# A change to a kernel

A Trainium2 kernel in Tile. Each change is traced through the code before it is run; then its result is given, and at the end why.

## The inputs

From the reference program:

~~~python
kernel_name = 'mk_decoder_postln_d4_seqx_r8_d4c26f'
~~~

The reference program's inputs, by name, type and shape:

~~~text
x: float32 [64, 64, 256]
ctx_2048: float32 [64, 64, 256]
mask_1xSxS2_ff0: float32 [1, 64, 64]
L0_attn_q_w: float32 [256, 256]
L0_attn_q_b: float32 [256]
L0_attn_k_w: float32 [16, 256]
L0_attn_k_b: float32 [16]
L0_attn_v_w: float32 [16, 256]
L0_attn_v_b: float32 [16]
L0_attn_o_w: float32 [256, 256]
L0_attn_o_b: float32 [256]
L0_ffn_wq_gate: int32 [704, 256]
L0_ffn_s_gate: float32 [704]
L0_ffn_wq_up: int32 [704, 256]
L0_ffn_s_up: float32 [704]
L0_ffn_wq_down: int32 [256, 704]
L0_ffn_s_down: float32 [256]
L1_attn_Wq: float32 [256, 2048]
L1_attn_bq: float32 [2048]
L1_attn_Wk: float32 [256, 128]
L1_attn_bk: float32 [128]
L1_attn_Wv: float32 [256, 128]
L1_attn_bv: float32 [128]
L1_attn_Wo: float32 [2048, 256]
L1_attn_bo: float32 [256]
L1_xattn_gamma: float32 []
L1_ffn_W_g: float32 [1024, 256]
L1_ffn_W_u: float32 [1024, 256]
L1_ffn_W_d: float32 [256, 1024]
L2_attn_w_qkv: float32 [768, 256]
L2_attn_w_swiglu: float32 [2048, 256]
L2_attn_w_out: float32 [256, 1024]
L2_xattn_w: float32 [256]
L2_xattn_u: float32 [256]
L2_ffn_weight: bfloat16 [256, 256]
L2_ffn_bias: bfloat16 [256]
L3_attn_Wq: float32 [256, 2048]
L3_attn_Wk: float32 [256, 2048]
L3_attn_Wv: float32 [256, 2048]
L3_attn_Wproj: float32 [2048, 256]
L3_attn_q_rms_w: float32 [128]
L3_attn_k_rms_w: float32 [128]
L3_attn_subln_w: float32 [128]
L3_xattn_Wq: float32 [256, 2048]
L3_xattn_bq: float32 [2048]
L3_xattn_Wk: float32 [256, 512]
L3_xattn_bk: float32 [512]
L3_xattn_Wv: float32 [256, 512]
L3_xattn_bv: float32 [512]
L3_xattn_Wo: float32 [2048, 256]
L3_xattn_qn_w: float32 [128]
L3_xattn_kn_w: float32 [128]
L3_ffn_w_fc: float32 [1024, 256]
L3_ffn_w_proj: float32 [256, 1024]
~~~

## The kernel

This version passes the check below. Parts that the changes do not touch are left out, as marked.

~~~python
import math
from contextlib import ExitStack
from types import SimpleNamespace
import concourse.bass as bass
import concourse.tile as tile
from concourse import bass_isa, mybir
from concourse.masks import make_identity
from concourse._compat import with_exitstack
F32 = mybir.dt.float32
BF16 = mybir.dt.bfloat16
FP8 = mybir.dt.float8e4
I32 = mybir.dt.int32
# ... lines 13 to 16 left out
P = 128
# ... lines 18 to 20 left out
NTOK = TG * P
# ... lines 22 to 26 left out
class Linear:
    def __init__(self, dec, shared):
# ... lines 29 to 33 left out
        dec.load(self.bias, dec.ins["l2_fb"].broadcast_to([P, D]))
# ... lines 35 to 38 left out
        nc.vector.tensor_scalar(self.wq, w, rws, None, ALU.mult, saturate=False)
        self.cols = dec.small(dec.n_groups, "xmax", bufs=1)
    def all_max(self, col, tag):
# ... lines 42 to 45 left out
        nc.vector.reciprocal(r, m)
        return m, r
    def largest(self, g):
        self.nc.vector.tensor_reduce(
            self.cols[:, g : g + 1], self.dec.X[g], AX.XY, ALU.max, apply_absolute_value=True
        )
# ... lines 52 to 58 left out
    def parts(self, g, pool, bank):
# ... lines 60 to 63 left out
        def quantized():
            st["xq"] = pool.tile([P, 2, NTOK], FP8, tag="xq8", name="xq8", bufs=1)
            for c in range(2):
                nc.vector.tensor_scalar(st["xq"][:, c, :], st["ps"][c], self.rxs, None, ALU.mult, saturate=False)
        def tiles(t0):
# ... lines 69 to 77 left out
            nc.vector.tensor_tensor(y, y, self.bias.unsqueeze(1).broadcast_to([P, 2, D]), ALU.add)
            nc.vector.tensor_tensor(x[:, t0 : t0 + 2, :], y, x[:, t0 : t0 + 2, :], ALU.add)
        ends = dec.normalized_parts(x, x)
        return [turn, quantized, lambda: tiles(0), lambda: tiles(2), *ends]
    def first(self, pool, bank, fill):
# ... lines 83 to 85 left out
        fill(5)
        self.scales()
        xq = pool.tile([P, 2, NTOK], FP8, tag="xq8", name="xq8", bufs=1)
# ... lines 89 to 114 left out
        fill(2)
        for t in range(TG):
            rows(t)
class ContextRows:
    def __init__(self, dec):
        self.dec = dec
        tiles = [(g, t) for g in range(dec.n_groups) for t in range(TG)][3::2][:14]
        self.dram = {}
        for g, t in tiles:
            for i in range(2):
                self.dram[g, t, i] = dec.tc.dram_tile([P, 512], F32, name=f"l3x_kv{i}_{g}_{t}")
        self.units = list(self.dram)
        self.tiles = set(tiles)
    def load(self):
        self.w = self.dec.keys_values_weight("l3x_wkv0")
    def fill(self, n, pool, tag, bufs, banks, copy):
        dec = self.dec
        while n and self.units:
            n -= 1
            g, t, i = self.units.pop(0)
            ps = dec.bank("kv", bufs=banks)
            for c in range(2):
                dec.nc.tensor.matmul(
                    ps, dec.CT[g][:, c, t * P : (t + 1) * P], self.w[:, i, c, :], start=c == 0, stop=c == 1
                )
            out = pool.tile([P, 512], F32, tag=tag, name="kv", bufs=bufs)
            copy(out, ps)
            dec.nc.sync.dma_start(out=self.dram[g, t, i], in_=out)
class L1Ffn:
    EPS = 1e-8
    def __init__(self, dec, shared):
        self.dec, self.nc, self.shared, self.state = dec, dec.nc, shared, {}
        self.ident = shared.tile([P, P], BF16, tag="ident", name="ident")
        self.nc.vector.tensor_copy(self.ident, dec.ident)
    def load(self):
# ... lines 150 to 154 left out
        for w, out, name in zip(self.raw, self.out, names):
            n = dec.ins[name].shape[1]
            dec.load(w.rearrange("p (c n) -> p c n", n=n), dec.ins[name].rearrange("(c p) n -> p c n", p=P))
            self.signs.append(out.rearrange("p (c n) -> p c n", n=n))
# ... lines 159 to 170 left out
    def quantize(self, g, pool=None):
# ... lines 172 to 177 left out
        def statistics():
            st["mv"], st["rstd"] = dec.mean_rstd(x, TG, self.EPS)
# ... lines 180 to 184 left out
        def scales():
            nc.vector.tensor_reduce(am, work, AX.X, ALU.max, apply_absolute_value=True)
            nc.vector.reciprocal(s, am)
# ... lines 188 to 196 left out
        halves = lambda f: [lambda: f(0), lambda: f(2)]
        return [statistics, *halves(normalize), scales, *halves(rounded), clipped]
    def turn(self, g, banks, row_banks, pool=None):
# ... lines 200 to 206 left out
        xt = pool.tile([P, 2, NTOK], BF16, tag="xt", name="xt")
        nc.scalar.copy(xt, ps)
        ps = flat(row_banks)
        for t in range(TG):
            nc.tensor.matmul(
                ps[:, t * P : (t + 1) * P], am[:, t : t + 1].broadcast_to([P, P]), dec.ident, start=True, stop=True
            )
        rows = pool.tile([P, NTOK], F32, tag="rows", name="rows")
        nc.scalar.copy(rows, ps)
        self.state[g] = xt, rows, am
class Decoder:
    def __init__(self, ctx, tc, ins, out):
        self.ctx, self.tc, self.nc = ctx, tc, tc.nc
        self.ins, self.out = ins, out
        self.n_groups = ins["x"].shape[0] // NTOK
        self.turn = 0
    def pool(self, ctx, name, bufs=2, **kw):
# ... lines 224 to 232 left out
    def small(self, n, tag, bufs=6):
# ... lines 234 to 239 left out
    def transpose4(self, in_blocks, name):
        ps = self.bank(name, tag="tr", bufs=2)
        for j, blk in enumerate(in_blocks):
            self.nc.tensor.transpose(ps[:, j * P : (j + 1) * P], blk, self.ident)
        return ps
    def transposed(self, src, pool, tag, bufs=None):
        xt = pool.tile([P, 2, NTOK], F32, tag=tag, name=tag, bufs=bufs)
# ... lines 247 to 250 left out
    def mean_rstd(self, src, n_tiles, eps):
        nc = self.nc
        n = src.shape[-1]
        parts = (n + 511) // 512
        st = self.smallp.tile([P, n_tiles, 6 * parts], F32, tag="bnst", name="bnst", bufs=4)
        mv = self.smallp.tile([P, n_tiles, 2], F32, tag="bnmv", name="bnmv", bufs=4)
        for t in range(n_tiles):
            for i in range(parts):
# ... lines 259 to 271 left out
    def normalized(self, out, z):
        for part in self.normalized_parts(out, z):
            part()
    def normalized_parts(self, out, z):
        nc, st = self.nc, {}
        def statistics():
            mv, rstd = self.mean_rstd(z, TG, 1e-5)
            st["mv"], st["rstd"] = mv, rstd
        def apply():
            nb = self.small(TG, "nmr", bufs=4)
            rstd = st["rstd"]
            nc.vector.scalar_tensor_tensor(nb, st["mv"][:, :, 0], -1.0, rstd, ALU.mult, ALU.mult)
            for t in range(TG):
                nc.scalar.activation(
                    out[:, t, :], z[:, t, :], AF.Identity, bias=nb[:, t : t + 1], scale=rstd[:, t : t + 1]
                )
        return [statistics, apply]
    def softmax_rows(self, p, scores, n, scale, sums):
# ... lines 290 to 294 left out
        for i in range(n):
            nc.scalar.activation(
# ... lines 297 to 301 left out
                accum_out=sums[:, i : i + 1],
            )
    def pipeline(self, items, stages):
        state = {}
# ... lines 306 to 313 left out
        return self.ring.tile([P, WCOLS], dtype, tag="w", name=name)
# ... lines 315 to 324 left out
    def spread(self, pool, name, n, dtype=F32):
        t = pool.tile([P, n], dtype, tag=name, name=name)
        self.load(t, self.ins[name].broadcast_to([P, n]))
# ... lines 328 to 330 left out
    def run(self, layers):
# ... lines 332 to 335 left out
        self.ring = self.pool(ctx, "ring", 8)
        self.X, self.CT, self.cns, self.l3_rows = [], [], [], []
        for g in range(self.n_groups):
            self.X.append(self.xpool.tile([P, TG, D], F32, tag=f"x{g}", name=f"x{g}"))
            self.CT.append(self.xpool.tile([P, 2, NTOK], F32, tag=f"ct{g}", name=f"ct{g}"))
# ... lines 341 to 345 left out
        steps = [
# ... lines 347 to 349 left out
        for n in layers:
            with ExitStack() as lctx:
                self.psum = self.pool(lctx, f"psum{n}", 2, space=PSUM, reuse_waits="tile")
                steps[n](lctx)
        for g in range(self.n_groups):
            for t in range(TG):
                at = g * NTOK + t * P
                nc.sync.dma_start(out=self.out[at : at + P, :], in_=self.X[g][:, t, :])
    def load_rows(self, g):
        if g < self.n_groups:
            self.load(self.X[g], self.ins["x"][g * NTOK : (g + 1) * NTOK, :].rearrange("(t p) d -> p t d", p=P))
    def load_context(self, g):
        rows = slice(g * NTOK, (g + 1) * NTOK)
# ... lines 363 to 365 left out
        self.cns.append(self.cn[:, g % 2])
        self.load(self.cns[g], self.ins["ctx"][rows, :].rearrange("(t p) d -> p t d", p=P))
    def constants(self):
# ... lines 369 to 371 left out
        def keep(t, pattern, base, mult, fill):
            nc.gpsimd.affine_select(
                out=t, in_=t, pattern=pattern, compare_op=ALU.is_ge, fill=fill, base=base, channel_multiplier=mult
# ... lines 375 to 381 left out
        self.same = new(P, "same")
# ... lines 383 to 415 left out
    def group_end(self, state, g, x, z, parts=1):
# ... lines 417 to 419 left out
        def apply(ts):
            if ts[0] == 0:
                nc.vector.scalar_tensor_tensor(nb, mv[:, :, 0], -1.0, rstd, ALU.mult, ALU.mult)
            for i in ts:
                nc.scalar.activation(
                    x[:, i, :], z[:, i, :], AF.Identity, bias=nb[:, i : i + 1], scale=rstd[:, i : i + 1]
                )
        n = TG // parts
        return [lambda i=i: apply(range(i * n, i * n + n)) for i in range(parts)]
    def channel_attention(self, state, p_tile, vt_tile, z_tile, s_banks, o_bank):
# ... lines 430 to 454 left out
        def divided(g, t):
            p, sm = state[g, t]
            nc.vector.reciprocal(sm, sm)
            vt = vt_tile()
            src = self.CT[g][:, :, t * P : (t + 1) * P].rearrange("p e (b s) -> p b e s", b=2)
            sums = sm.rearrange("p (b e) -> p b e", b=2)
            for b in range(2):
                nc.gpsimd.tensor_tensor(
                    vt[:, b], src[:, b], sums[:, b].unsqueeze(2).broadcast_to([P, 2, S]), ALU.mult
# ... lines 464 to 474 left out
        return scores, divided, values
# ... lines 476 to 485 left out
    def l0_attn(self, ctx):
# ... lines 487 to 489 left out
        wk = ctx.enter_context(self.tc.tile_pool(name="l0a", bufs=2, reuse_waits="tile"))
# ... lines 491 to 494 left out
        nc.vector.tensor_copy(mask, self.causal64.unsqueeze(1).broadcast_to([P, 4, S]))
# ... lines 496 to 501 left out
        wide = lambda a: a.unsqueeze(2).broadcast_to([P, 16, S])
        groups, state = {}, {}
        def prepare(g):
            xt = wk.tile([P, 2, NTOK], F32, tag="xt", name="xt", bufs=1)
            qT = wk.tile([P, 2, NTOK], F32, tag="qT", name="qT")
            kbd = wk.tile([P, 2, NTOK], F32, tag="kbd", name="kbd")
# ... lines 508 to 520 left out
            def keys_values():
# ... lines 522 to 536 left out
                nc.vector.tensor_tensor(v, psv, vb.unsqueeze(1).broadcast_to([P, TG, 16]), ALU.add)
# ... lines 538 to 540 left out
            def queries(h):
                if h == 0:
                    nc.gpsimd.tensor_tensor(xb, self.X[g], ob.unsqueeze(1).broadcast_to([P, TG, D]), ALU.add)
# ... lines 544 to 553 left out
        def scores(g, t):
# ... lines 555 to 572 left out
            nc.vector.tensor_tensor(s, s4, mx4.unsqueeze(3).broadcast_to([P, 4, 4, S]), ALU.subtract)
# ... lines 574 to 576 left out
        def probabilities(s):
# ... lines 578 to 580 left out
            nc.vector.reciprocal(sm, sm)
            nc.gpsimd.tensor_tensor(s3, s3, wide(sm), ALU.mult)
        def turned(s):
            pts = []
            for h in range(2):
# ... lines 586 to 590 left out
                pts.append(pt)
# ... lines 592 to 610 left out
        def ended(g, t, ps):
            xb, z = groups[g][3:]
            self.tile_sum(groups, g, t, z, ps[:, :D], xb[:, t, :])
            if t == TG - 1:
                ends.extend(self.group_end(groups, g, self.X[g], z, 2))
        ends = []
        tiles = [(g, t) for g in range(self.n_groups) for t in range(TG)]
# ... lines 618 to 629 left out
        E = mybir.EngineType
        with self.tc.manual_schedule(engines={E.PE, E.Activation, E.DVE, E.Pool, E.SP}):
            for part in prepare(0):
                part()
            parts = []
            for i in range(n + TG + 2):
                behind = ends.pop(0) if ends else None
                if 4 <= i <= n + 3:
                    ended(*tiles[i - 4], state.pop((i - 4, "ps")))
                if i < n:
                    g, t = tiles[i]
                    if t == 0 and g + 1 < self.n_groups:
                        parts = prepare(g + 1)
# ... lines 643 to 651 left out
                if parts:
                    parts.pop(0)()
# ... lines 654 to 658 left out
                if behind:
                    behind()
# ... lines 661 to 666 left out
            for part in ends:
                part()
    def l0_both(self, ctx):
# ... lines 670 to 672 left out
        wk = ctx.enter_context(self.tc.tile_pool(name="l0b", bufs=2, reuse_waits="tile"))
        ws = []
        for name, sc_name, n, parts in (
# ... lines 676 to 678 left out
        ):
# ... lines 680 to 682 left out
            r3 = raw[:, : parts * n].rearrange("p (c n) -> p c n", c=parts)
            w3 = raw.bitcast(F32)[:, : parts * n].rearrange("p (c n) -> p c n", c=parts)
            self.load(r3[:, :full, :], ins[name][: full * P, :].rearrange("(c p) n -> p c n", p=P))
            blocks = [(slice(0, P), c) for c in range(full)]
            if full < parts:
                rest = slice(0, ins[name].shape[0] - full * P)
                self.load(r3[rest, full, :], ins[name][full * P :, :])
                blocks.append((rest, full))
# ... lines 691 to 694 left out
            ws.append(w3)
        wg, wu, wd = ws
        state, ends = {}, []
        scores, divided, values = self.channel_attention(
# ... lines 699 to 705 left out
        def turn(g):
            xt = wk.tile([P, 2, NTOK], F32, tag="xt", name="xt")
# ... lines 708 to 713 left out
        def hidden(g, i):
# ... lines 715 to 720 left out
            h = wk.tile([P, NTOK], F32, tag="hid", name="hid", bufs=4)
# ... lines 722 to 724 left out
        def down(g, i):
            h, n = state.pop((g, "h", i))
            if i == 0:
                state[g, "acc"] = [
                    self.psum.tile([P, 2, D], F32, tag="acc", name="acc", bufs=2) for _ in range(2)
# ... lines 730 to 742 left out
        units = [(g, i) for g in range(self.n_groups) for i in range(HC)]
        at = {HC * (g - 1) + t - (1 if g == 1 else 2): (g, t) for g in range(1, self.n_groups) for t in range(TG)}
        self.l1_weights()
        E = mybir.EngineType
        with self.tc.manual_schedule(engines={E.PE, E.Activation, E.DVE, E.Pool}):
            turn(0)
            for u in range(-1, len(units) + 2):
                behind = ends.pop(0) if ends else None
                if 0 <= u < len(units):
                    hidden(*units[u])
                if behind:
                    behind()
                if u - 1 in at:
                    divided(*at[u - 1])
                if u in at:
                    scores(*at[u])
                if u >= 0 and (u + 1) % HC == 0 and (u + 1) // HC < self.n_groups:
# ... lines 760 to 768 left out
            for part in ends:
                part()
    def l1_weights(self):
# ... lines 772 to 778 left out
        for i in range(2):
            r = self.weight(f"l1_wo{i}").rearrange("p (h n) -> p h n", h=8)
            self.load(r, ins["l1_wo"][i * 8 * DH : (i + 1) * 8 * DH, :].rearrange("(h p) n -> p h n", p=P))
            raw.append(r.rearrange("p h n -> p n h"))
# ... lines 783 to 785 left out
    def l1_output_weight(self, first):
        nc = self.nc
        wo, half, raw = self.l1w[2:]
        if first:
            nc.vector.tensor_reduce(wo, raw[0], AX.X, ALU.add)
            nc.vector.tensor_copy(self.l1_ident, self.ident)
            nc.vector.tensor_copy(
                self.l1_mask.rearrange("p (t n) -> p t n", t=TG), self.same.unsqueeze(1).broadcast_to([P, TG, P])
# ... lines 794 to 797 left out
    def l1_turn(self, g, bank):
        nc, xt = self.nc, self.l1_xt[:, g % 2]
        for c, copy in enumerate((nc.vector.tensor_copy, nc.scalar.copy)):
# ... lines 801 to 804 left out
    def l1_attn(self, ctx):
        nc = self.nc
        DH = 128
        wk = ctx.enter_context(self.tc.tile_pool(name="l1a", bufs=2, reuse_waits="tile"))
# ... lines 809 to 812 left out
        state, ends = {}, []
        def ring(name):
            return self.bank(name, tag="tr", bufs=3)
        def keys_values(g):
            xt = self.l1_xt[:, g % 2]
            for name, w_, b_ in (("kT", wkk, bk), ("vT", wvv, bv)):
                t_ = wk.tile([P, NTOK], F32, tag=name, name=name)
# ... lines 820 to 841 left out
        def turned(g):
# ... lines 843 to 848 left out
            nc.vector.reciprocal(sm, sm)
            xb = wk.tile([P, TG, D], F32, tag="xb", name="xb", bufs=3)
            nc.gpsimd.tensor_tensor(xb, self.X[g], bo.unsqueeze(1).broadcast_to([P, TG, D]), ALU.add)
            state[g, "pt"] = pt, xb
        def values(g):
            pt, xb = state.pop((g, "pt"))
            _, sm, v = state.pop(g)
# ... lines 856 to 858 left out
            ot = wk.tile([P, NTOK], F32, tag="ot", name="ot")
            nc.scalar.copy(ot, ps)
            state[g, "o"] = ot, sm, xb
        def output(g):
            ot, sm, xb = state.pop((g, "o"))
            pss = []
            for t in range(TG):
                if t % 2 == 0:
                    pss.append(self.psum.tile([P, 2, D], F32, tag="acc", name="o", bufs=2))
                nc.tensor.matmul(pss[-1][:, t % 2, :], ot[:, t * P : (t + 1) * P], wo, start=True, stop=True)
            state[g, "z"] = wk.tile([P, TG, D], F32, tag="z", name="z"), pss, sm, xb
        def sums(g, half):
# ... lines 871 to 884 left out
        n = self.n_groups
        E = mybir.EngineType
        with self.tc.manual_schedule(engines={E.PE, E.Activation, E.DVE, E.Pool}):
            for i in range(n + 4):
                behind = ends.pop(0) if ends else None
                if i + 1 < n:
                    self.l1_turn(i + 1, lambda: ring("xt"))
                if behind:
                    behind()
# ... lines 894 to 897 left out
                if i >= 4:
                    sums(i - 4, 1)
                if i < n:
                    keys_values(i)
                if 3 <= i <= n + 2:
                    output(i - 3)
                    sums(i - 3, 0)
                if 2 <= i <= n + 1:
                    values(i - 2)
            for part in ends:
                part()
    def l1_both(self, ctx):
        shared = self.pool(ctx, "l1b", 1)
        later, first = [], L1Ffn(self, shared)
        for body in (self.l1_xattn, self.l1_ffn):
            with ExitStack() as part:
                self.psum = self.pool(part, "psum_" + body.__name__, 2, space=PSUM, reuse_waits="tile")
                body(part, shared, later, first)
    def l1_xattn(self, ctx, shared, later, first):
        nc, ins = self.nc, self.ins
        wk = self.pool(ctx, "l1x", 2)
# ... lines 919 to 935 left out
        dram = lambda name, shape: [
            self.tc.dram_tile(shape, F32, name=f"l1x_{name}{g}") for g in range(self.n_groups)
        ]
        xd, rd, sd, qd = (dram(n, [NTOK, D]) for n in "xrsq")
# ... lines 940 to 942 left out
        state = {}
        def load(g, t):
# ... lines 945 to 947 left out
            for r in range(4):
                rows = slice(t * P + 32 * r, t * P + 32 * r + 32)
                part = slice(32 * r, 32 * r + 8)
                self.load(
                    cr[i][part],
                    ins["ctx"][g * NTOK + rows.start : g * NTOK + rows.stop, :].rearrange("(j d) c -> d j c", d=8),
                )
                self.load(xr[i][part], xd[g][rows, :].rearrange("(j d) c -> d j c", d=8))
            self.load(xr[i][8:P:32].rearrange("r j q -> r (j q)"), none)
        def scored(new, old, j, half):
            sqs, sks = [], []
            for k in range(2):
                if new is not None:
                    sqs.append(bank("sq"))
            for k in range(2):
                if old is not None:
                    sks.append(bank("sk"))
            group = lambda r: slice(32 * r, 32 * r + 32)
            ra, rb = 2 * half, 2 - 2 * half
            for n in range(2):
                part = slice(n * P, (n + 1) * P)
                for k, ps in enumerate(sqs):
                    x_, c_, rows = xr[new % NB], cr[new % NB], group(ra + k)
                    nc.tensor.matmul(ps[:, n, :], x_[rows, j, part], c_[rows, j, :], start=True, stop=True)
                for k, ps in enumerate(sks):
                    x_, c_, rows = xr[old % NB], cr[old % NB], group(rb + k)
                    nc.tensor.matmul(ps[:, n, :], c_[rows, j, part], x_[rows, j, :], start=True, stop=True)
            for k, ps in enumerate(sqs):
# ... lines 976 to 979 left out
            for k, ps in enumerate(sks):
# ... lines 981 to 1011 left out
        def store(i):
# ... lines 1013 to 1022 left out
            if t == TG - 1:
                sm = shared.tile([NH, D], F32, tag="sm", name="sm", bufs=2)
                self.load(sm, sd[g][:NH, :])
                later[:] = [
                    (4, lambda: inverted(g, sm)), (2, lambda: fetched(g)), (3, lambda: added(g)),
                    (2, lambda: normalized(g)),
# ... lines 1029 to 1031 left out
        def inverted(g, sm):
            nc.vector.reciprocal(sm, sm)
            nc.vector.tensor_scalar(sm, sm, gamma[:NH, 0:1], None, ALU.mult)
            nc.sync.dma_start(
                out=qd[g].rearrange("(h d) c -> h d c", d=8), in_=sm.unsqueeze(1).broadcast_to([NH, 8, D])
# ... lines 1037 to 1045 left out
        def normalized(g):
            z = state.pop((g, "z"))
            mv, rstd = self.mean_rstd(z, TG, 1e-5)
            for t in range(TG):
                nc.gpsimd.tensor_scalar(
                    self.X[g][:, t, :], z[:, t, :], mv[:, t, 0:1], rstd[:, t : t + 1], ALU.subtract, ALU.mult
                )
        tiles = [(g, t) for g in range(self.n_groups) for t in range(TG)]
# ... lines 1054 to 1056 left out
        engines = {mybir.EngineType.PE, mybir.EngineType.Activation, mybir.EngineType.DVE}
        before, turn, wait, units = None, None, 0, 0
        first.load()
        ahead = first.weights() + first.quantize(0) + [lambda: first.turn(0, bank("xt"), bank("rows"))]
        with self.tc.manual_schedule(engines=engines):
            for step in range(n + 2):
# ... lines 1063 to 1066 left out
                for j in range(4):
# ... lines 1068 to 1078 left out
                    if before is not None:
                        weighted(*before)
                    before = (old, j, es) if old is not None else None
# ... lines 1082 to 1084 left out
            weighted(*before)
    def quantized_rows(self, out, src, n_tiles, n, eps, work, levels):
# ... lines 1087 to 1094 left out
        nc.vector.reciprocal(s, am)
# ... lines 1096 to 1106 left out
    def l1_ffn(self, ctx, shared, later, first):
        nc = self.nc
        HC = 8
        wk = ctx.enter_context(self.tc.tile_pool(name="l1f", bufs=2, reuse_waits="tile"))
        wg, wu, wd = first.signs
        state = first.state
        def hidden(g, i):
            xt, rows, _ = state[g]
# ... lines 1115 to 1118 left out
            h = wk.tile([P, NTOK], F32, tag="hid", name="hid", bufs=5)
# ... lines 1120 to 1123 left out
        def down(g, i):
            h = state.pop((g, i))
            if i == 0:
                state[g, "acc"] = [
                    self.psum.tile([P, 2, D], F32, tag="acc", name="acc", bufs=2) for _ in range(2)
# ... lines 1129 to 1143 left out
        with self.tc.manual_schedule(engines={mybir.EngineType.PE}):
            units = [(g, i) for g in range(self.n_groups) for i in range(HC)]
            parts, wait = [], 0
            for n in range(len(units) + 2):
                if n < len(units):
                    g, i = units[n]
                    if i == 0 and g + 1 < self.n_groups:
                        parts = first.quantize(g + 1, wk)
# ... lines 1152 to 1154 left out
                if n < len(units):
                    for _ in range(2 if i < 3 else 1):
                        if parts:
                            parts.pop(0)()
                    if i == HC - 2 and g + 1 < self.n_groups:
# ... lines 1160 to 1164 left out
    def l2_l3(self, ctx):
        shared = self.pool(ctx, "l2s", 1)
        linear = Linear(self, shared)
        self.context = ContextRows(self)
        for body in (self.l2_mix, self.l3_attentions):
            with ExitStack() as part:
                self.psum = self.pool(part, "psum_" + body.__name__, 2, space=PSUM, reuse_waits="tile")
                body(part, linear)
    def l2_mix(self, ctx, linear):
        nc, ins = self.nc, self.ins
        EPS, HC, NB = 1.1920929e-07, 8, NTOK // S
        wk = self.pool(ctx, "l2m", 2)
# ... lines 1177 to 1179 left out
        for c in range(2):
            w = self.weight(f"l2_wsg{c}")
            self.load(w, ins["l2_wsg"][c * P : (c + 1) * P, :])
            wsg.append(w)
# ... lines 1184 to 1189 left out
        fill = lambda n: context.fill(n, wk, "hid", 4, 3, nc.scalar.copy)
        w, u = self.column("l2_w", 2), self.column("l2_u", 2)
        decay = wk.tile([P, 2, NB, S], F32, tag="decay", name="decay", bufs=1)
        for c in range(2):
            nc.vector.tensor_copy(decay[:, c], w[:, c : c + 1].unsqueeze(2).broadcast_to([P, NB, S]))
            nc.vector.memset(decay[:, c, :, 0:1], NEG_INF)
        state = {}
# ... lines 1197 to 1206 left out
        def start(g):
# ... lines 1208 to 1215 left out
            xt = wk.tile([P, 2, NTOK], F32, tag="xt", name="xt")
            for c in range(2):
                turned(x, xt[:, c, :], c)
            y = wk.tile([P, TG, D], F32, tag="y", name="y", bufs=1)
            state[g] = [xt, em, r, y]
        def qkv(g, t):
            xt, em, r, _ = state[g]
            pqk, pv = bank("qk"), bank("v")
            for ps, c0, n in ((pqk, 0, 512), (pv, 512, D)):
                for c in range(2):
                    nc.tensor.matmul(
                        ps[:, :n], xt[:, c, t * P : (t + 1) * P], wqkv[:, c, c0 : c0 + n], start=c == 0, stop=c == 1
                    )
            s2 = self.small(2, "ss2")
            for i in range(2):
                sq = wk.tile([P, D], F32, tag="sq", name="sq")
                nc.scalar.activation(sq, pqk[:, i * D : (i + 1) * D], AF.Square, accum_out=s2[:, i : i + 1])
            nc.vector.scalar_tensor_tensor(
                s2, s2, 1.0 / D, em[:, t : t + 1].broadcast_to([P, 2]), ALU.mult, ALU.add
            )
            nc.gpsimd.tensor_tensor(s2, s2, self.neg_half[:, :2], ALU.pow)
            eq = wk.tile([P, D], F32, tag="eq", name="eq", bufs=3)
            nc.scalar.activation(eq, pqk[:, :D], AF.Exp, scale=s2[:, 0:1])
            wv = wk.tile([P, 2, D], F32, tag="wv", name="wv")
            nc.scalar.activation(wv[:, 1, :], pqk[:, D:], AF.Exp, scale=s2[:, 1:2])
            nc.vector.scalar_tensor_tensor(wv[:, 0, :], pv[:, :D], r[:, t : t + 1], wv[:, 1, :], ALU.mult, ALU.mult)
            nc.gpsimd.tensor_scalar(eq, eq, 1.0, None, ALU.add)
            state[g, t] = eq, wv
        def mixed(g, t):
            eq, wv = state.pop((g, t))
            ps = bank("cum")
            nc.tensor.matmul(ps, self.tri, wv.rearrange("p i d -> p (i d)"), start=True, stop=True)
            nc.vector.scalar_tensor_tensor(eq, ps[:, D:], 1e-6, eq, ALU.add, ALU.mult)
            nc.vector.reciprocal(eq, eq)
            nc.vector.tensor_tensor(state[g][3][:, t, :], ps[:, :D], eq, ALU.mult)
        def outputs_turned(g):
            y = state.pop(g)[3]
            yt = wk.tile([P, 2, NTOK], F32, tag="yt", name="yt")
            for c in range(2):
                turned(y, yt[:, c, :], c)
            state[g, "yt"] = yt
        def hidden(g, i):
            yt = state[g, "yt"]
            pg, pu = self.bank("gate", bufs=3), self.bank("up", bufs=3)
            for ps, c0 in ((pg, 1024), (pu, 0)):
                for c in range(2):
                    nc.tensor.matmul(
                        ps, wsg[c][:, c0 + i * P : c0 + (i + 1) * P], yt[:, c, :], start=c == 0, stop=c == 1
                    )
            h = wk.tile([P, NTOK], F32, tag="hid", name="hid", bufs=4)
            nc.scalar.activation(h, pg, AF.Silu)
            nc.vector.tensor_tensor(h, h, pu, ALU.mult)
            state[g, "h", i] = h
        def down(g, i):
            h = state.pop((g, "h", i))
            if i == 0:
                state[g, "acc"] = [
                    self.psum.tile([P, 2, D], F32, tag="acc", name="acc", bufs=2) for _ in range(2)
                ]
            for t in range(TG):
                nc.tensor.matmul(
                    state[g, "acc"][t // 2][:, t % 2, :], h[:, t * P : (t + 1) * P], wout[:, i, :],
                    start=i == 0 and t % 2 == 0, stop=i == HC - 1, skip_group_check=True,
                )
            if i < HC - 1:
                return
            x, acc = self.X[g], state.pop((g, "acc"))
            z = wk.tile([P, TG, D], F32, tag="z", name="z")
            for t in range(TG):
                nc.vector.scalar_tensor_tensor(
                    z[:, t, :], x[:, t, :], 2.0, acc[t // 2][:, t % 2, :], ALU.mult, ALU.add
                )
            self.normalized(x, z)
        def recurrence(g):
            x, v = self.X[g], self.CT[g]
            last = g == self.n_groups - 1
            ks = {}
            if not last:
                k = wk.tile([P, 2, NTOK], F32, tag="k", name="k", bufs=1)
            y = wk.tile([P, 2, NTOK], F32, tag="yx", name="yx", bufs=1)
            halves = []
            for c in range(2):
                e = es[c]
                o = wk.tile([P, NTOK + 1], F32, tag="o", name="o", bufs=1)
                pq = wk.tile([P, 2, NTOK + 1], F32, tag="pq", name="pq", bufs=1)
                ev = wk.tile([P, 2, NTOK], F32, tag="ev", name="ev", bufs=1)
                def keys(c=c):
                    ks[c] = turned(x, None if last else k[:, c, :], c)
                def maximum(c=c, o=o):
                    nc.gpsimd.memset(o[:, 0:1], NEG_INF)
                    nc.vector.tensor_tensor_scan(
                        o[:, 1:], decay[:, c].rearrange("p b t -> p (b t)"), ks[c], 0.0, ALU.add, ALU.max
                    )
                def factors(c=c, o=o, e=e):
                    nc.vector.scalar_tensor_tensor(
                        e[:, 0, :], o[:, :NTOK], u[:, c : c + 1], ks[c], ALU.subtract, ALU.subtract
                    )
                    nc.vector.scalar_tensor_tensor(
                        e[:, 1, :], o[:, :NTOK], w[:, c : c + 1], ks[c], ALU.add, ALU.subtract
                    )
                    nc.vector.memset(e[:, 0:2, :].rearrange("p i (b t) -> p i b t", b=NB)[:, :, :, 0:1], NEG_INF)
                    nc.scalar.activation(e[:, 2:4, :], e[:, 0:2, :], AF.Relu)
                    if last:
                        nc.scalar.activation(e[:, 2:4, :], e[:, 2:4, :], AF.Exp, scale=-1.0)
                    nc.scalar.activation(e[:, 0:2, :], e[:, 0:2, :], AF.Relu, scale=-1.0)
                    rest = e[:, 0:2, :] if last else e
                    nc.scalar.activation(rest, rest, AF.Exp, scale=-1.0)
                def sums(c=c, e=e, ev=ev, pq=pq):
                    eng = nc.gpsimd if last and c == 1 else nc.vector
                    eng.tensor_tensor(
                        ev, e[:, 2:4, :], v[:, c, :].unsqueeze(1).broadcast_to([P, 2, NTOK]), ALU.mult
                    )
                    nc.gpsimd.memset(pq[:, :, 0:1], 0.0)
                    for i, add in enumerate((ev[:, 1, :], e[:, 3, :])):
                        nc.vector.tensor_tensor_scan(pq[:, i, 1:], e[:, 1, :], add, 0.0, ALU.mult, ALU.add)
                def outputs(c=c, e=e, ev=ev, pq=pq):
                    eng = nc.gpsimd if last and c == 0 else nc.vector
                    eng.tensor_tensor(
                        pq[:, :, :NTOK], pq[:, :, :NTOK], e[:, 0, :].unsqueeze(1).broadcast_to([P, 2, NTOK]), ALU.mult
                    )
                    eng.tensor_tensor(pq[:, 1, :NTOK], pq[:, 1, :NTOK], e[:, 2, :], ALU.add)
                    eng.tensor_tensor(pq[:, 0, :NTOK], pq[:, 0, :NTOK], ev[:, 0, :], ALU.add)
# ... lines 1338 to 1344 stand in the diff
                    ps = bank("yx")
                    for j in range(2):
                        for c in range(2):
                            at = (2 * i + j) * P
                            nc.tensor.transpose(
                                ps[:, j * D + c * P : j * D + (c + 1) * P], y[:, c, at : at + P], self.ident
                            )
# ... lines 1352 to 1365 stand in the diff
                mixed(g, t - 1)
            return [
# ... lines 1368 to 1376 stand in the diff
                if n < len(slots):
                    g, i = slots[n]
                    if i == 0:
                        parts = mixing(g + 1) if g + 1 < self.n_groups else []
                    hidden(g, i)
# ... lines 1382 to 1406 stand in the diff
        sq = wk.tile([P, 4, P], F32, tag="sq", name="sq")
        nc.scalar.activation(sq, p3, AF.Square)
        r = self.small(4, "hr" + tag)
        nc.vector.tensor_reduce(r, sq, AX.X, ALU.add)
        self.rsqrt(r, r, 1.0 / P, eps)
        nc.vector.tensor_tensor(out, p3, r.unsqueeze(2).broadcast_to([P, 4, P]), ALU.mult)
    def heads_transposed(self, wk, src, tag, scale=None, bufs=2):
        ps = self.transpose4([src[:, h, :] for h in range(4)], tag)
        out = wk.tile([P, 4, P], F32, tag=tag, name=tag, bufs=bufs)
        flat = out.rearrange("p h t -> p (h t)")
        if scale is None:
            self.copy(flat, ps)
        else:
            nc = self.nc
            nc.scalar.activation(flat, ps, AF.Copy, scale=scale)
        return out
    def project(self, ps, lhs, w, cols, bias=None):
        for c in range(2):
            self.nc.tensor.matmul(ps, lhs(c), w(c, cols), start=c == 0, stop=c == 1 and bias is None)
        if bias is not None:
            self.add_row(ps, bias)
    def head_probs(self, wk, qT, kT, bias, kv_shared):
        nc = self.nc
        ps = self.bank("s")
        for h in range(4):
            k = kT if kv_shared else kT[:, h, :]
            nc.tensor.matmul(ps[:, h * P : (h + 1) * P], qT[:, h, :], k, start=True, stop=True)
        s = wk.tile([P, 4, P], F32, tag="s", name="s")
        nc.vector.scalar_tensor_tensor(
            s, ps.rearrange("p (h i) -> p h i", h=4), 1.0 / math.sqrt(P), bias, ALU.mult, ALU.add
        )
        sm = self.small(4, "smh")
        self.softmax_rows(s, s, 4, 1.0, sm)
        nc.vector.reciprocal(sm, sm)
        return s, sm
    def head_values(self, wk, s, sm, v, kv_shared):
        nc = self.nc
        pt = self.heads_transposed(wk, s, "pt")
        ps = self.bank("pv")
        for h in range(4):
            vv = v if kv_shared else v[:, h, :]
            nc.tensor.matmul(ps[:, h * P : (h + 1) * P], pt[:, h, :], vv, start=True, stop=True)
        y = wk.tile([P, 4, P], F32, tag="y", name="y")
        nc.vector.tensor_tensor(
            y, ps.rearrange("p (h d) -> p h d", h=4), sm.unsqueeze(2).broadcast_to([P, 4, P]), ALU.mult
        )
        return y
    def head_output(self, acc, yt, w, hb):
        for h in range(4):
            n = 4 * hb + h
            self.nc.tensor.matmul(
                acc[:, :D], yt[:, h, :], w[n // 8][:, (n % 8) * D : (n % 8 + 1) * D], start=n == 0, stop=n == 15
            )
    def head_units(self):
        return [(g, t, hb) for g in range(self.n_groups) for t in range(TG) for hb in range(4)]
    def big_weight(self, name):
        ws = []
        for i in range(2):
            w = self.weight(f"{name}{i}")
            if self.ins[name].shape[0] == D:
                self.load(w, self.ins[name][i * P : (i + 1) * P, :])
            else:
                self.load(
                    w.rearrange("p (h n) -> p h n", n=D),
                    self.ins[name][i * 1024 : (i + 1) * 1024, :].rearrange("(h p) n -> p h n", p=P),
                )
            ws.append(w)
        return ws
    def keys_values_weight(self, name):
        w = self.weight(name).rearrange("p (i c n) -> p i c n", i=2, c=2)
        for i, n in enumerate(("l3x_wk", "l3x_wv")):
            self.load(w[:, i], self.ins[n].rearrange("(c p) n -> p c n", p=P))
        return w
    def distances(self, pool):
        nc = self.nc
        half = lambda b: slice(b * S, (b + 1) * S)
        dist = pool.tile([P, S], F32, tag="dist", name="dist", bufs=1)
        for b in range(2):
            nc.gpsimd.iota(
                dist[half(b)], pattern=[[1, S]], base=0, channel_multiplier=-1, allow_small_or_imprecise_dtypes=True
# ... lines 1487 to 1495 left out
    def l3_attentions(self, ctx, linear):
        wk = ctx.enter_context(self.tc.tile_pool(name="l3a", bufs=2, reuse_waits="tile"))
        steps = [(g, t, hb) for g in range(self.n_groups) for t in range(TG) for hb in range(2)]
        n = len(steps)
        none = lambda *a: None
        with self.tc.manual_schedule(engines={mybir.EngineType.PE}):
            one, two = self.l3_attn(wk, steps, linear), self.l3_xattn(wk, steps)
# ... lines 1503 to 1556 left out
    def l3_attn(self, wk, steps, linear):
        nc = self.nc
        EPS = 1e-5
        fill = lambda n: self.context.fill(n, wk, "q", 3, 2, nc.scalar.copy)
# ... lines 1561 to 1564 left out
        wide = lambda a, n: a.unsqueeze(2).broadcast_to([P, a.shape[1], n])
        xts, zs, state, accs = {}, {}, {}, {}
        def projected(i, w, u, tag, bufs):
            g, t, hb = steps[i]
# ... lines 1569 to 1605 left out
        def scores(i):
            hb = steps[i][2]
# ... lines 1608 to 1631 left out
        def values(i):
            pt, sm = state.pop((i, "pt")), state.pop((i, "s"))[1]
            pss = [self.bank("y", tag="y", bufs=2) for _ in range(2)]
# ... lines 1635 to 1645 left out
            for h2 in range(2):
# ... lines 1647 to 1650 left out
                ys.append(y)
# ... lines 1652 to 1661 left out
        def output(i):
            g, t, hb = steps[i]
# ... lines 1664 to 1678 left out
        def start(i):
            g, t, hb = steps[i]
            if (t, hb) == (0, 0):
                if g + 1 < self.n_groups:
                    ahead[:] = linear.parts(g + 1, wk, bank)
# ... lines 1684 to 1687 left out
        def end(i):
            g, t, hb = steps[i]
# ... lines 1690 to 1695 left out
            if (t, hb) == (TG - 1, 0) and g + 1 < self.n_groups:
                xts[g + 1] = self.transposed(self.X[g + 1], wk, "xt")
        ahead, bank = [], lambda name: self.bank(name, bufs=2)
        linear.first(wk, bank, fill)
        (wq, wkk), wv, wp = self.l3a_qk, self.big_weight("l3a_wv"), self.big_weight("l3a_wproj")
        bias = self.distances(wk)
        xts[0] = wk.tile([P, 2, NTOK], F32, tag="xt", name="xt")
# ... lines 1703 to 1706 left out
    def l3_xattn(self, wk, steps):
# ... lines 1708 to 1716 left out
        def load():
# ... lines 1718 to 1720 left out
            self.load(w.bq, ins["l3x_bq"].broadcast_to([P, WCOLS]))
        def load_biases():
            both_ = wk.tile([P, 2, 512], F32, tag="bias", name="biases", bufs=1)
            w.bk, w.bv = both_[:, 0], both_[:, 1]
            for t, name in ((w.bk, "l3x_bk"), (w.bv, "l3x_bv")):
                self.load(t, ins[name].broadcast_to([P, 512]))
# ... lines 1727 to 1729 left out
        xts, zs, tiles, state, context = {}, {}, {}, {}, self.context
# ... lines 1731 to 1735 left out
        def ready(i):
            return steps[i][:2] in context.tiles
        def loaded(i):
            for k, name in enumerate("kv"):
                t = wk.tile([P, 4, P], F32, tag=name, name=name, bufs=2)
                self.load(t.rearrange("p h d -> p (h d)"), context.dram[(*steps[i][:2], k)])
# ... lines 1742 to 1753 left out
        def query(i, u):
            g, t, hb = steps[i]
            if u == 0:
                state[i, "r"] = self.small(8, "hrq")
                if hb == 0:
# ... lines 1759 to 1764 left out
                    nc.gpsimd.tensor_tensor(k, k, r.unsqueeze(2).broadcast_to([P, 4, P]), ALU.mult)
# ... lines 1766 to 1772 left out
        def late(i):
            g, t, hb = steps[i]
# ... lines 1775 to 1785 left out
        def key_turned(i):
            g, t, hb = steps[i]
            if hb == 0:
                tiles[g, t, "k"] = self.heads_transposed(wk, state.pop((i, "k")), "kT", both, bufs=3)
        def scores(i):
            g, t, hb = steps[i]
# ... lines 1792 to 1799 left out
            wide = lambda a: a.unsqueeze(2).broadcast_to([P, 8, S])
            s = wk.tile([P, 8, S], F32, tag="s", name="s")
            nc.vector.tensor_tensor(s, ps.rearrange("p (h k) -> p h k", h=8), wide(r), ALU.mult)
            nc.vector.tensor_tensor(s, s, mask.unsqueeze(1).broadcast_to([P, 8, S]), ALU.add)
# ... lines 1804 to 1808 left out
            nc.vector.reciprocal(sm, sm)
# ... lines 1810 to 1817 left out
        def values(i):
            g, t, hb = steps[i]
            pt, (v, vs) = state.pop((i, "pt")), tiles[g, t, "v"]
            pss = [self.bank("y", tag="y", bufs=2) for _ in range(2)]
# ... lines 1822 to 1830 left out
            for h2 in range(2):
                yt = wk.tile([P, 4, P], F32, tag=("y", "yt")[h2], name="yt", bufs=2)
                self.copy(yt.rearrange("p j q -> p (j q)"), pss[h2])
                yts.append(yt)
            state[i, "yt"] = yts
        def output(i):
            g, t, hb = steps[i]
# ... lines 1838 to 1856 left out
        def end(i):
            g, t, hb = steps[i]
            if (t, hb) == (TG - 1, 0) and g + 1 < self.n_groups:
                rows(g + 1)
            if hb == 1 and i + 1 < len(steps) and ready(i + 1):
                loaded(i + 1)
            if len(steps) - i in (12, 8):
# ... lines 1864 to 1872 left out
    def ternary(self, name):
# ... lines 1874 to 1878 left out
        nc.vector.tensor_reduce(col, w, AX.X, ALU.add, apply_absolute_value=True)
# ... lines 1880 to 1884 left out
        for i in range(4):
            part = w[:, i * 512 : (i + 1) * 512]
            below = self.CT[3 + i // 2][:, i % 2, :]
            nc.gpsimd.tensor_scalar(below, part, thr[:, 1:2], None, ALU.is_lt)
            nc.vector.scalar_tensor_tensor(part, part, thr[:, 0:1], below, ALU.is_gt, ALU.subtract)
        return w.rearrange("p (c n) -> p c n", n=n), gam
    def l3_quantized(self, out, src, n):
        nc, st = self.nc, {}
        def statistics():
            mv, rstd = self.mean_rstd(src, n, 1e-6)
            nb = self.small(n, "nmr", bufs=4)
            nc.vector.scalar_tensor_tensor(nb, mv[:, :, 0], -1.0, rstd, ALU.mult, ALU.mult)
            st["nb"], st["rstd"] = nb, rstd
        def normalized(ts):
            for t in ts:
                nc.scalar.activation(
                    out[:, t, :], src[:, t, :], AF.Identity, bias=st["nb"][:, t : t + 1], scale=st["rstd"][:, t : t + 1]
                )
        def clipped():
# ... lines 1904 to 1906 left out
            nc.vector.reciprocal(s, am)
# ... lines 1908 to 1912 left out
        return [statistics, lambda: normalized(range(half)), lambda: normalized(range(half, n)), clipped]
    def l3_prepare(self, g):
        rows = self.CT[g].rearrange("p c n -> p (c n)").rearrange("p (t d) -> p t d", t=TG)
        self.l3_rows.append(rows)
        return self.l3_quantized(rows, self.X[g], TG)
    def l3_ffn(self, ctx):
# ... lines 1919 to 1923 left out
        wk = self.pool(ctx, "l3f", 2)
        groups, state = {}, {}
        def turn(g):
            xt = wk.tile([P, 2, NTOK], F32, tag="xt", name="xt")
# ... lines 1928 to 1931 left out
        def hidden(g, t):
# ... lines 1933 to 1943 left out
            for part in self.l3_quantized(hn, h, 1):
                part()
# ... lines 1946 to 1961 left out
        tiles = [(g, t) for g in range(self.n_groups) for t in range(TG)]
        n = len(tiles)
        with self.tc.manual_schedule(engines={mybir.EngineType.PE}):
            for g in range(len(self.l3_rows), AHEAD):
                for part in self.l3_prepare(g):
                    part()
            turn(0)
            parts = []
            for i in range(n + 2):
                if i >= 2:
                    ht = turned(state.pop(i - 2))
                if i < n:
                    g, t = tiles[i]
                    if t == 0 and g + AHEAD < self.n_groups:
                        parts += self.l3_prepare(g + AHEAD)
                    if t == TG - 1 and g + 1 < self.n_groups:
# ... lines 1978 to 1981 left out
                if parts:
                    parts.pop(0)()
# ... lines 1984 to 2065 left out
~~~

## The check

Each version is built for the chip and then run in the instruction-level simulator with its race detector on. The run must end, and the outputs must be finite and agree with the reference within bounds. A version can fail by a data race, a semaphore race, a deadlock, NaN or inf, wrong values, a read of memory that it has not written, or a refusal by the build. The simulator fills memory that was never written with NaN and refuses most reads of bytes that still belong to an earlier tile. Tile gives a tile its slot at its first write; tiles of one tag take their slots in the order in which the code first writes them, while other ready work may be reordered; a deadlock over slots is found when the kernel is built.

## Change 1, to the kernel above

~~~diff
--- before.py
+++ after.py
@@ -1338,7 +1338,7 @@
                 def divided(c=c, pq=pq):
                     nc.vector.reciprocal(pq[:, 1, :NTOK], pq[:, 1, :NTOK])
                     nc.vector.tensor_tensor(y[:, c, :], pq[:, 0, :NTOK], pq[:, 1, :NTOK], ALU.mult)
-                halves.append(([keys], [maximum, factors], [sums, outputs], [divided]))
+                halves.append(([keys], [maximum, factors], [sums, outputs, divided]))
             def finish():
                 z = wk.tile([P, TG, D], F32, tag="z", name="z")
                 for i in range(2):
@@ -1352,14 +1352,9 @@
                     nc.vector.tensor_tensor(
                         z[:, 2 * i : 2 * i + 2, :], ps.rearrange("p (t d) -> p t d", t=2), x[:, 2 * i : 2 * i + 2, :], ALU.add
                     )
-                self.normalized(x, z)
-                linear.largest(g)
-            if not last:
-                halves = [(a, b, c + d) for a, b, c, d in halves]
+                return [*self.normalized_parts(x, z), lambda: linear.largest(g)]
             steps = [part for parts in zip(*halves) for half in parts for part in half]
-            if last:
-                steps[-2:] = steps[:-3:-1]
-            return steps + [lambda: None, finish]
+            return steps, finish
         def mixing(g):
             def two(t):
                 qkv(g, t)
@@ -1368,9 +1363,11 @@
                 lambda: start(g), lambda: qkv(g, 0), lambda: two(1), lambda: two(2), lambda: two(3),
                 lambda: mixed(g, 3), lambda: None, lambda: outputs_turned(g),
             ]
+        def ended(parts):
+            for part in parts:
+                part()
         with self.tc.manual_schedule(engines={mybir.EngineType.PE}):
-            for part in mixing(0):
-                part()
+            ended(mixing(0))
             slots = [(g, i) for g in range(self.n_groups) for i in range(HC)]
             parts, behind, done = [], [], []
             for n in range(len(slots) + 2):
@@ -1382,25 +1379,42 @@
                 if n >= 2:
                     down(*slots[n - 2])
                     if slots[n - 2][1] == HC - 1:
-                        behind += [(n + 2, part) for part in recurrence(slots[n - 2][0])]
-                        if slots[n - 2][0] == self.n_groups - 2:
-                            finish, behind[-1] = behind[-1][1], (0, lambda: None)
+                        g = slots[n - 2][0]
+                        if g < self.n_groups - 1:
+                            steps, before = recurrence(g)
+                            if g < self.n_groups - 2:
+                                steps += [lambda: None, lambda f=before: ended(f())]
+                            behind += [(n + 2, part) for part in steps]
                 if n == len(slots) - 1:
-                    h = state[g, "h", i]
+                    h = state[slots[n][0], "h", slots[n][1]]
                     nc.scalar.activation(self.small(1, "none", bufs=1), h[:, 0:1], AF.Exp, scale=0.0)
                 for _ in range(2 if n < len(slots) - HC else 3):
                     if behind and n >= behind[0][0]:
                         behind.pop(0)[1]()
                 if parts:
                     parts.pop(0)()
+            ended(part for _, part in behind)
+        with self.tc.manual_schedule(engines={mybir.EngineType.PE, mybir.EngineType.DVE}):
             fill(6)
             self.l3a_qk = [self.big_weight(name) for name in ("l3a_wq", "l3a_wk")]
-            for k, (_, part) in enumerate(behind):
-                if k == len(behind) - 1:
-                    fill(15)
-                part()
-                if k == 5:
-                    finish()
+            (keys0, keys1, *factors, sums0, outputs0, divided0, sums1, outputs1, divided1), finish = recurrence(
+                self.n_groups - 1
+            )
+            keys0()
+            keys1()
+            ended(factors)
+            statistics, apply, largest = before()
+            fill(15)
+            statistics()
+            sums0()
+            apply()
+            outputs0()
+            sums1()
+            outputs1()
+            largest()
+            divided1()
+            divided0()
+            ended(finish())
     def head_rms(self, wk, ps, out, eps, tag):
         nc = self.nc
         p3 = ps.rearrange("p (h d) -> p h d", h=4)
~~~

### Trace

1. The diff, hunk by hunk.
 - Hunk 1: each `halves` entry has three lists; `divided` follows `outputs`. Tags concerned: `pq`, `yx`.
 - Hunk 2: `finish` returns `[statistics, apply, largest]` instead of running them; `recurrence` returns `steps, finish`; the reversal for the last group goes.
 - Hunk 3: a helper `ended(parts)` calls each part; `ended(mixing(0))` replaces a loop.
 - Hunk 4: in the slot loop `recurrence` is called only for `g < self.n_groups - 1`, and `before` holds a group's `finish`. The `h` lookup uses `slots[n]`. The PE-only block then ends and a second block opens with `engines={PE, DVE}`, holding the weight loads and the whole last recurrence in a handwritten order. Tags: `pq`, `ev`, `o`, `yx`, `z`, `hid`, and the banks of `fill`.

2. Does the unpacking fit? `zip(*halves)` over two entries gives keys0, keys1; then maximum0, factors0, maximum1, factors1; then sums0, outputs0, divided0, sums1, outputs1, divided1. That is 12 parts. The left side names 2, a starred list, and 6, so `*factors` gets 4. The count fits.

3. Does `before` hold the right function? For g = n_groups-2 the test `g < self.n_groups - 2` is false, so nothing is appended and `before` remains that group's `finish`. For earlier groups `lambda f=before: ended(f())` binds early. The last group does not enter the `if`, so `before` survives to the second block. `statistics, apply, largest = before()` takes three items: two from `normalized_parts`, one lambda. It fits.

4. Does reassigning `g` break the `h` lookup? At n = len(slots)-1 the lookup uses `slots[n][0]` and `slots[n][1]`, and `hidden(g, i)` stored that key earlier in the same trip. The printed `mixing(g + 1)` call comes before the reassignment. No stale name is read there.

5. Order of the last group in the new block. The trace order is keys0, keys1, maximum0, factors0, maximum1, factors1, the transposes and adds of `before()`, fill(15), statistics, sums0, apply, outputs0, sums1, outputs1, largest, divided1, divided0, then `finish()`. DVE is in the engine set of this block, so its instructions are issued in the order of the code; Pool and Activation are not in the set.

6. `y` (tag `yx`, bufs=1). The last group's `y` is first written by divided1. The previous group's `y` is last read by the transposes in `before()`, which stand earlier on PE. The slot comes free in time.

7. `o` (bufs=1). o0 is written in maximum0 and last read in factors0; o1 is first written by the memset in maximum1. The DVE order is factors0, then the scan of maximum1, so o0 is free before o1 is needed.

8. `ev` (bufs=1). ev0 is written by `nc.vector` in sums0 (for c == 0 `eng` is the vector engine) and read by the scan and by outputs0. outputs0 runs on `nc.gpsimd` when `last and c == 0`. ev1 is first written in sums1 by `nc.gpsimd`. All readers of ev0 precede it in the code, and none stands behind anything that needs ev1.

9. `pq` is declared inside `for c in range(2)` as `pq = wk.tile([P, 2, NTOK + 1], F32, tag="pq", name="pq", bufs=1)`, so pq0 and pq1 share one slot. pq0 is first written in sums0 by `nc.gpsimd.memset(pq[:, :, 0:1], 0.0)`, then by two DVE scans, then by outputs0 on Pool. Its remaining accesses are in divided0: `nc.vector.reciprocal(pq[:, 1, :NTOK], ...)` and the product into `y[:, 0, :]`. Hence pq0 cannot be released before divided0 has run.

10. pq1 is first written in sums1 by the Pool memset of `pq[:, :, 0:1]`. That needs the single slot of tag `pq`, so it waits for divided0. The two DVE scans of sums1, `nc.vector.tensor_tensor_scan(pq[:, i, 1:], ...)`, write the same tile pq1; they need its slot as well.

11. Can divided0 run before those scans? divided0 is DVE only. On DVE the fixed order is: scans of pq0, (apply's `nb`), scans of pq1, outputs1 (vector, since c == 1), largest, divided1, divided0. divided0 stands behind the scans of pq1. So the scans of pq1 wait for the slot of pq0, the slot waits for divided0, and divided0 waits for its turn behind the scans. That is a closed cycle.

12. Why did the earlier order not meet it? There `steps[-2:] = steps[:-3:-1]` also put divided1 before divided0 in the code, and `pq` had one slot too. But that block listed only PE in `manual_schedule`, so DVE's ready work could be reordered: divided0 is ready once outputs0 is done, and the scheduler could take it while pq1 waited. The new engine set removes exactly that freedom. For the middle groups divided0 stands before sums1, and they are still traced in the PE-only block, so they do not meet the cycle.

13. Could some other line give pq1 its own slot? `self.pool(ctx, "l2m", 2)` sets a default of 2, but `bufs=1` is explicit on the tile, and the tag is the same constant for c = 0 and 1. The body of `pool` is left out; nothing printed makes the two tiles distinct. The slot also cannot be overwritten early, since divided0 still has to read pq0.

14. Remaining places. `fill(15)` uses tag `hid` with 4 buffers and copies on Activation, as its lambda says; each tile is released by its DMA. `z` has the pool's two buffers, and the previous group's z is read by apply before the last `finish()`. The body of `bank` is left out; in the code the `yx` banks of `before()` stand after factors0 and factors1, which read the `ks` of their own halves. No further fault shows in these lines.

15. Weighing. The unpacking, the closures and the other one-buffer tags hold. The cycle over the one `pq` slot does not depend on timing: with DVE in code order, sums1 can never obtain its tile. The scheduler should find no instruction it can place, so the build is expected to stop with a slot deadlock, before any simulation of values or races.

Verdict before the run: it deadlocks (chance of passing: 5 in 100).

### Result

The version deadlocked.

~~~text
DeadlockException: Deadlock detected!
Tile pq_16964 (needed by I-17124, InstMemset from kernel.py::1328) is waiting for a slot of tag 'pq' (without tag= or offset=, a tile's tag is its name) of pool 'l2m' (bufs=1); all of that tag's slots are held by pq_16961.
Tile l3a_wproj0_17315 (needed by I-17316, InstDMACopy from kernel.py::316) is waiting for a slot of tag 'w' of pool 'ring' (bufs=8); all of that tag's slots are held by l2x_e1_14183, l3a_wk0_16955, l3a_wk1_16957, l3a_wq0_16951, l3a_wq1_16953, l3a_wv0_17311, l3a_wv1_17313, l3x_wkv0_14184.
If the tiles on a line above must be live at the same time, raise bufs= for their tag or give some of them another tag.
  line 2076, in kernel: with tile.TileContext(nc) as tc:
~~~

## Trying a fix

Step 11 found this cycle: `pq_16961` is pq0, and `pq_16964` is pq1 at the memset of `sums1`. The `w` line likely follows from it, since `l2x_e1_14183` awaits `outputs1`. The repair tried here places `divided0()` before `sums1()`, keeping one buffer.

~~~diff
--- before.py
+++ after.py
@@ -1410,9 +1410,9 @@
             apply()
             outputs0()
+            divided0()
             sums1()
             outputs1()
             largest()
             divided1()
-            divided0()
             ended(finish())
     def head_rms(self, wk, ps, out, eps, tag):
~~~

pq0 now has its last use before the first write of pq1, so no scan stands in front of the release that it needs. `y` is first written by `divided0`, after the transposes of `before()` have read the previous one. No tile or space is added. The main risk is a second slot wait hidden by the first, above all the `w` slot of `l3a_wproj0`, whose other holders should come free once the recurrence finishes. Chance of passing: 91 in 100.

The patched version passed the check.

The run confirms that `divided0()` ahead of `sums1()` cures the fault; the patched version was not run on a chip. DVE now waits for the Pool work of `outputs0` before the scans of pq1, but with one buffer any order that builds and writes pq0 first must do so, since those scans then need the slot that `divided0` frees. A second `pq` buffer is another place to mend, if space allows. The `w` reading guessed at left-out lines. "other holders should come free" is wrong for the `l3a` weights, loaded for the later attention.

## Why change 1 failed

The rule comes from the code: where a tag has one slot and a manual schedule fixes an engine to code order, that engine's last use of the first tile must precede its first instruction on the second. The earlier kernel also had one `pq` slot and `divided1` before `divided0`, but its block listed only PE, so `divided0` could move ahead.

On a chip. The build stops while the instructions are being ordered, so no program exists and nothing reaches a chip.

The trace in hindsight. Steps 9 to 11 decided it, and the message bears them out. Step 12 rightly names the added DVE entry as what removed the freedom. Step 14 rested partly on the left-out body of `bank`, and step 13 closed the left-out `pool` by the explicit `bufs=1`; the result settles that doubt, since the two tiles do share one slot. The trace did not look at the `w` ring. The message lists it as a second wait, likely downstream, and the patched version passed with its weight loads unchanged.

To carry over. When an engine is added to a manual schedule's set, check each one-slot tag written twice in that block: that engine's last use of the first tile must stand before its first instruction on the second tile, because the scheduler can no longer move it forward. The same check applies to a tag of n slots when all n are held: the fixed engine's last use of at least one of those n tiles must stand before its first instruction on the next tile; and it applies to a release on another engine that itself waits for a later instruction of the fixed engine.
